# A change to a kernel

A Trainium2 kernel in raw Bass. Each change is traced through the code before it is run; then its result is given, and at the end why.

## The inputs

From the reference program:

~~~python
kernel_name = 'mk_conv_attn_hybrid_d2_conv_nchw256_r4_ddac19'
~~~

The reference program's inputs, by name, type and shape:

~~~text
x: float32 [4, 64, 56, 56]
L0_conv_w1c: float32 [32, 64]
L0_conv_b1c: float32 [32]
L0_conv_w2c: float32 [32, 64]
L0_conv_b2c: float32 [32]
L0_conv_w3c: float32 [64, 64]
L0_conv_b3c: float32 [64]
L0_conv_bn1_g: float32 [32]
L0_conv_bn1_b: float32 [32]
L0_conv_bn1_m: float32 [32]
L0_conv_bn1_v: float32 [32]
L0_conv_cw1: float32 [32, 32]
L0_conv_bn2_g: float32 [32]
L0_conv_bn2_b: float32 [32]
L0_conv_bn2_m: float32 [32]
L0_conv_bn2_v: float32 [32]
L0_conv_cw2: float32 [8, 32]
L0_conv_cw2_b: float32 [8]
L1_attn_att_w: float32 [192]
L1_attn_z_w: float32 [64, 128]
L1_attn_z_b: float32 [64]
L1_attn_r_w: float32 [64, 128]
L1_attn_r_b: float32 [64]
L1_attn_f_w: float32 [64, 128]
L1_attn_f_b: float32 [64]
L1_ffn_Wg: float32 [64, 8]
L1_ffn_bg: float32 [8]
L1_ffn_W1: float32 [8, 64, 256]
L1_ffn_b1: float32 [8, 256]
L1_ffn_W2: float32 [8, 256, 64]
L1_ffn_b2: float32 [8, 64]
~~~

## The kernel

This version passes the check below. Parts that the changes do not touch are left out, as marked.

~~~python
from contextlib import ExitStack
import numpy as np
import concourse.bass as bass
from concourse import mybir
F32 = mybir.dt.float32
F16 = mybir.dt.float16
ALU = mybir.AluOpType
ACT = mybir.ActivationFunctionType
AX = mybir.AxisListType
B, C, H, W = 4, 64, 56, 56
PIX = H * W
PAIRS = B // 2
# ... lines 13 to 15 left out
NH, SP = 8, 8
NQ = 4
ROWS = 8
CH = ROWS * W
NCH = H // ROWS
# ... lines 21 to 30 left out
    at, out = 0, {}
# ... lines 32 to 44 left out
        def sb(name, shape, dt=F32):
            return ctx.enter_context(nc.sbuf_tensor(name, shape, dt))
        def sem(name):
            return ctx.enter_context(nc.semaphore(name))
# ... lines 49 to 57 left out
        half = sb("cp_half", [128, 2])
# ... lines 59 to 77 left out
        def vec(name):
            a = CONV_COLS["vec"][0] + VEC[name]
            return cst[:, a:a + 1]
        def mat(name, i=0, n=128):
            a = CONV_COLS[name][0] + i * n
            return cst[:, a:a + n]
# ... lines 84 to 106 left out
                def link(ins):
                    n[0] += 1
                    ins.then_inc(dve, 1)
                    v.wait_ge(dve, n[0])
# ... lines 111 to 200 left out
def conv_main(nc, x, cst, front, win, x3_dram, x3_sent, conv_out, tres_in, last_in, early_added):
    with ExitStack() as ctx:
        def sb(name, shape, dt=F32):
            return ctx.enter_context(nc.sbuf_tensor(name, shape, dt))
        def psum(name, shape):
            return ctx.enter_context(nc.psum_tensor(name, shape, F32))
        def sem(name):
            return ctx.enter_context(nc.semaphore(name))
# ... lines 209 to 215 left out
        top = sb("cm_top", [128, 2, CH])
# ... lines 217 to 233 left out
        top_done = sem("cm_top_done")
# ... lines 235 to 250 left out
        LAST = STEPS - 1
# ... lines 252 to 254 left out
        def mat(name, n=128):
            a = CONV_COLS[name][0]
            return cst[:, a:a + n]
        def vec(name):
            a = CONV_COLS["vec"][0] + VEC[name]
            return cst[:, a:a + 1]
# ... lines 261 to 268 left out
        with nc.Block() as block:
# ... lines 270 to 387 left out
            def _(act):
# ... lines 389 to 392 left out
                def hidden(s):
# ... lines 394 to 397 left out
                    act.activation(hid[0:n, s % 2, :, :], ps_hid[0:n, :, 0:CH], ACT.Relu,
                                   bias=vec("t2")[0:n]).then_inc(hrelu_done, 1)
                def logits(s):
                    act.wait_ge(logit_done, s + 1)
                    act.activation(lg[:, s % RING, :], ps_lg[:, 0:CH], ACT.Identity,
                                   bias=lane_bias(s)).then_inc(logit_out, 1)
# ... lines 404 to 414 left out
                def sums_out(c):
# ... lines 416 to 419 left out
                    act.copy(cout[:, :, :], ps_acc[:, :, 0:CH]).then_inc(acc_out, 1)
                def place(c):
# ... lines 422 to 426 left out
                    for q in range(NQ):
                        part = slice(32 * q, 32 * q + 32)
                        ins = act.copy(rden_d[part, q, :], rden_q[part, :, :].rearrange("p h n -> p (h n)"))
                    ins.then_inc(rden_placed, 1)
                def widened(c):
# ... lines 432 to 434 left out
                    act.copy(rden[:, :], ps_lg[:, 0:CH]).then_inc(wide_out, 1)
# ... lines 436 to 455 left out
            def _(pe):
                def hidden(s):
# ... lines 458 to 461 left out
                    for q in range(n):
                        for b in range(B):
                            rows = slice(32 * b, 32 * b + 32)
                            ins = pe.matmul(ps_hid[32 * q:32 * q + 32, b, 0:CH], mat("cw1")[rows, 32 * b:32 * b + 32],
                                            diff[rows, s % ND, q, :], start=True, stop=True,
                                            tile_position=(32 * b, 32 * q))
                    ins.then_inc(hid_done, 1)
                def logits(s):
# ... lines 470 to 473 left out
                    if k < 2 and c >= 1:
                        pe.wait_ge(top_done, 2 * (c - 1) + k + 1)
# ... lines 476 to 481 left out
                def rotate(c, turn):
                    pe.wait_ge(run_done, min(N, (c + 1) * STEPS + turn))
                    if turn == 1:
                        pe.wait_ge(top_done, 2 * c + 1)
# ... lines 486 to 493 left out
                def sums(s, hs):
# ... lines 495 to 500 left out
                    for r in range(4):
                        ins = pe.matmul(ps_acc[32 * r:32 * r + 32, hs, 0:CH + EXT], mat("tap_in", 32),
                                        prod[:, hs, r, :], start=(k == 0), stop=(k == STEPS - 1),
                                        tile_position=(0, 32 * r))
# ... lines 505 to 521 left out
TT = 128
NT = -(-PIX // TT)
LAST = PIX - (NT - 1) * TT
GROUP = 4
NG = -(-NT // GROUP)
E, HID = 8, 256
HT = E * HID // 128
EP = E // 2
# ... lines 530 to 535 left out
TVEC = {n: i for i, n in enumerate(["keep", "one", "wa", "wb", "wc", "bz", "br", "bf"])}
# ... lines 537 to 540 left out
def columns_of(k):
    return slice(k * CH, (k + 1) * CH) if isinstance(k, int) else bass.ds(k * CH, CH)
def tile_tokens(n):
    return TT if n < NT - 1 else LAST
def group_tiles(g):
    return range(GROUP * g, min(NT, GROUP * (g + 1)))
def attention(nc, tok, tres, xa, xhat, xT, xs, vh, vl, wa, attn, early_added, last_in, t1_dram, in_t, rden_dram):
    with ExitStack() as ctx:
        def sb(name, shape, dt=F32):
            return ctx.enter_context(nc.sbuf_tensor(name, shape, dt))
        def psum(name, shape):
            return ctx.enter_context(nc.psum_tensor(name, shape, F32))
# ... lines 553 to 573 stand in the diff
        den = sb("at_den", [DP, DN])
        var = sb("at_var", [128, PAIRS, 2 * NT])
        rstd = sb("at_rstd", [128, PAIRS, 2 * NT])
        mhalf = sb("at_mhalf", [128, 2 * NT])
        flat = attn[:, :, :].rearrange("p b n -> p (b n)")
        sq = flat[:, 0:NT * 128].rearrange("p (n c) -> p n c", c=128)
        hi = [attn[:, B - PAIRS + t, :].bitcast(F16)[:, 0:PIX] for t in range(PAIRS)]
        lo = [attn[:, B - PAIRS + t, :].bitcast(F16)[:, PIX:2 * PIX] for t in range(PAIRS)]
        stage = flat[:, 0:2 * CH].rearrange("p (a n) -> p a n", a=2)
        moved_half = flat[:, 2 * CH:4 * CH].rearrange("p (a n) -> p a n", a=2)
        ps_s = psum("at_ps_s", [128, 2, 2, BANK])
        ps_m = psum("at_ps_m", [128, RB, BANK])
        ps_a = psum("at_ps_a", [128, BANK])
        SL = (NT + 1) // 2
# ... lines 588 to 595 stand in the diff
        turned_out = sem("at_turned_out")
        squared = sem("at_squared")
        var_done = sem("at_var_done")
# ... lines 599 to 603 left out
        hi_done = sem("at_hi_done")
# ... lines 605 to 607 left out
        spread = [sem(f"at_spread{b}") for b in range(B)]
        v_done = sem("at_v_done")
        vh_done = sem("at_vh_done")
        vl_done = sem("at_vl_done")
        rough_done = sem("at_rough_done")
        rough_max = sem("at_rough_max")
        top_done = sem("at_top_done")
        top_turned = sem("at_top_turned")
        top_half = sem("at_top_half")
        top_in = sem("at_top_in")
# ... lines 618 to 630 left out
        def mat(name, i=0, n=128):
            a = TOK_COLS[name][0] + i * n
            return tok[:, a:a + n]
        def vec(name):
# ... lines 635 to 661 stand in the diff
            return ps_m[:, g % 2, :] if t == 0 else ps_s[:, 0, g % 2, :]
        def back_bank(t, g):
            if t == 0:
                return ps_a if g % 2 else ps_m[:, RB - 1, :]
            return ps_s[:, 1, g % 2, :]
        def sum_rows(m):
            return slice(64, 128) if m % 2 == 0 else slice(0, 64)
        def group_rows(g):
            return tile_tokens(group_tiles(g)[-1])
        def group_columns(g):
            tiles = group_tiles(g)
            return slice(tiles[0] * TT, tiles[0] * TT + sum(tile_tokens(n) for n in tiles))
        def first_bank(k):
            return ps_s[:, k % 4 // 2, k % 2, 0:CH]
        with nc.Block() as block:
            @block.sync
            def _(sp):
                for t in range(PAIRS):
                    sp.wait_ge(early_added, t + 1)
                    sp.wait_ge(added, t + 1)
# ... lines 682 to 700 stand in the diff
                        sp.dma_start(halves[:, a, :],
                                     stage[64 * a + C - 1:64 * a + C, n % 2, :]
                                     .rearrange("p (a n) -> p a n", n=DN)).then_inc(gathered, 16)
# ... lines 704 to 710 left out
                    sp.dma_start(rden[:, :], rden_dram.broadcast_to([128, CH])).then_inc(rden_in, 16)
                stack(0)
                for i in range(B * NCH):
                    if i >= 2:
                        denominators(*divmod(i - 2, NCH), i - 2)
                    maxima(*divmod(i, NCH))
                    if i == 0:
                        stack(1)
                    if i == (B - 1) * NCH:
                        sp.wait_ge(score_done, 2 * NCH * SL)
# ... lines 721 to 731 stand in the diff
                        w = group_rows(g)
                        rows = slice(2 * GROUP * g, min(2 * NT, 2 * GROUP * (g + 1)))
                        pool.wait_ge(var_done, t * NG + g + 1)
                        pool.tensor_tensor(rstd[0:w, t, rows], var[0:w, t, rows], mhalf[0:w, rows],
                                           ALU.pow).then_inc(rstd_done, 1)
                def finish(m, k, n, par):
                    at = attn[sum_rows(m), 2 * (m // 2) + 1, columns_of(k)]
                    pool.wait_ge(divided, n + 2)
                    pool.wait_ge(half_in, (n + 1) * 16)
                    pool.tensor_tensor(at, stage[sum_rows(m), par, :], moved_half[sum_rows(m), par, :],
# ... lines 742 to 744 left out
                    pool.tensor_tensor(at, at, rden[sum_rows(m), :], ALU.mult).then_inc(divided, 1)
# ... lines 746 to 750 left out
            def _(pe):
                def turn(t, g):
# ... lines 753 to 762 left out
                    ins.then_inc(turned, 1)
                def turn_back(t, g):
# ... lines 765 to 767 left out
                    elif g >= 2:
                        pe.wait_ge(back_out, t * NG + g - 1)
                    for n in group_tiles(g):
                        w = tile_tokens(n)
                        ins = pe.transpose(back_bank(t, g)[:, (n % GROUP) * TT:(n % GROUP) * TT + w],
# ... lines 773 to 809 stand in the diff
                        if s == 0 and isinstance(n, int) and n == 0:
                            pe.wait_ge(prob_zero, 1)
                        elif s == 0:
                            pe.wait_ge(sums_out, n)
                        pe.wait_ge(exp_done, n * SL + s + 1)
# ... lines 815 to 870 stand in the diff
                            if s < NG:
# ... lines 872 to 889 stand in the diff
            @block.scalar
            def _(act):
                def query_half(b, k, u, bank):
# ... lines 893 to 899 stand in the diff
                    for s in range(SL):
                        if step != (0, 0):
                            n = i - 1
                            act.wait_ge(score_done, n * SL + s + 1)
                            if s == SL - 1 and step != (0, 1):
                                act.wait_ge(sum_done, n * SL)
                            elif NP <= s < SL - 1:
                                act.wait_ge(sum_done, n * SL + s - NP + 1)
                            elif s < NP and step != (0, 1):
                                act.wait_ge(sum_done, n * SL + s - NP)
# ... lines 910 to 922 left out
                def turn_out(t, g):
                    tiles = group_tiles(g)
                    w = group_rows(g)
                    here = slice(tiles[0], tiles[-1] + 1)
                    act.wait_ge(turned, t * NG + g + 1)
                    act.copy(xT[0:w, t, here, :].rearrange("p n c -> p (n c)"),
                             turn_bank(t, g)[0:w, 0:128 * len(tiles)])
                    if t > 0:
                        act.wait_ge(var_done, g + 1)
                    act.activation(sq[0:w, here, :].rearrange("p n c -> p (n c)"),
                                   turn_bank(t, g)[0:w, 0:128 * len(tiles)], ACT.Square).then_inc(turned_out, 1)
                def turn_back_out(t, g):
                    at = group_columns(g)
                    bank = back_bank(t, g)[:, 0:at.stop - at.start]
# ... lines 937 to 948 stand in the diff
                    if g >= 2:
                        turn_back_out(0, g - 2)
                act.wait_ge(ready, 1)
                for k in range(NCH):
                    query_half(0, k, k, first_bank(k))
                steps(act, body)
            @block.vector
            def _(v):
                n = [0]
                def link(ins):
                    n[0] += 1
                    ins.then_inc(chain, 1)
                    v.wait_ge(chain, n[0])
                def query_rest(b, k, u, bank):
                    v.wait_ge(vh_done, u + 1)
                    v.scalar_tensor_tensor(out=vl[:, b, columns_of(k)], in0=bank, scalar=vbias[:, :],
                                           in1=vh[:, b, columns_of(k)], op0=ALU.add,
                                           op1=ALU.subtract).then_inc(vl_done, 1)
                def rows(g):
                    return slice(2 * GROUP * g, min(2 * NT, 2 * GROUP * (g + 1)))
                def by_row(tile, g):
                    tiles = group_tiles(g)
# ... lines 971 to 975 left out
                def variance(t, g):
                    w = group_rows(g)
                    v.wait_ge(turned_out, t * NG + g + 1)
                    link(v.tensor_reduce(var[0:w, t, rows(g)], by_row(sq, g), AX.X, ALU.add))
                    v.tensor_scalar(var[0:w, t, rows(g)], var[0:w, t, rows(g)], 1.0 / C, EPS, ALU.mult,
                                    ALU.add).then_inc(var_done, 1)
                def normalize(t, g):
                    at = by_row(xT[:, t, :, :], g)
                    v.wait_ge(rstd_done, t * NG + g + 1)
                    v.tensor_tensor(at, at, rstd[0:group_rows(g), t, rows(g)].unsqueeze(2).broadcast_to(list(at.shape)),
                                    ALU.mult).then_inc(normed, 1)
                def lower(g):
                    at = group_columns(g)
                    v.wait_ge(hi_done, g + 1)
                    v.scalar_tensor_tensor(out=lo[0][:, at], in0=back_bank(0, g)[:, 0:at.stop - at.start],
                                           scalar=vec("keep"), in1=hi[0][:, at], op0=ALU.mult,
                                           op1=ALU.subtract).then_inc(split, 1)
                def second_half(t):
# ... lines 994 to 1005 stand in the diff
                        v.memset(xT[:, t, 0:NT - 1, c], 1.0)
                        ins = v.memset(xT[0:LAST, t, NT - 1:NT, c], 1.0)
                    return ins
# ... lines 1009 to 1022 stand in the diff
                for t in range(PAIRS):
                    add(t)
                for g in range(NG + 3):
                    if g < NG:
                        variance(0, g)
                    if 1 <= g <= NG:
# ... lines 1029 to 1036 stand in the diff
                def block_out(n, par):
                    v.wait_ge(sum_done, n * SL + SL)
                    v.wait_ge(divided, n + 1)
                    v.tensor_copy(stage[:, par, :], ps_a[:, 0:CH]).then_inc(sums_out, 1)
                def invert(n):
                    v.wait_ge(gathered, (n + 1) * 32)
# ... lines 1043 to 1083 stand in the diff
def gates_and_experts(nc, tok, ffn_c, wa, xhat, xT, attn, tres, in_t, t1_dram, out):
    with ExitStack() as ctx:
        def sb(name, shape, dt=F32):
            return ctx.enter_context(nc.sbuf_tensor(name, shape, dt))
        def sem(name):
            return ctx.enter_context(nc.semaphore(name))
        R = NT * 2
# ... lines 1091 to 1113 left out
        part = sb("ge_part", [128, EP, CH])
# ... lines 1115 to 1121 left out
        hi = [own16[t][:, 2, :] for t in range(PAIRS)]
        lo = [own16[t][:, 3, :] for t in range(PAIRS)]
# ... lines 1124 to 1158 left out
        turned = sem("ge_turned")
# ... lines 1160 to 1165 left out
        hi_done = sem("ge_hi_done")
# ... lines 1167 to 1186 left out
        def mat(name, i=0, n=128):
            cols, tile = (FFN_COLS, ffn) if name in FFN_COLS else (TOK_COLS, tok)
            a = cols[name][0] + i * n
            return tile[:, a:a + n]
        def vec(name):
            a = TOK_COLS["tvec"][0] + TVEC[name]
            return tok[:, a:a + 1]
# ... lines 1194 to 1200 left out
        def tokens_of(g):
            tiles = group_tiles(g)
# ... lines 1203 to 1214 left out
        with nc.Block() as block:
            @block.sync
            def _(sp):
                sp.dma_start(ffn[:, :], ffn_c).then_inc(ffn_in, 16)
                sp.dma_start(tres[:, 1, :], t1_dram[1]).then_inc(in_t[1], 16)
                def stack(t, p):
                    sp.wait_ge(split, t * NG + (4 if p == 0 else NG))
                    at = cut(p)
                    for i in range(2):
                        part_i = slice(64 * i, 64 * i + 64)
                        sp.dma_start(own16[t][0:64, i, at], hi[t][part_i, at]).then_inc(stacked[t][p], 16)
# ... lines 1226 to 1228 left out
                def body(b, k, u, before):
                    if (b, k) == (1, NCH - 2):
                        for p in range(2):
                            stack(1, p)
                    sp.wait_ge(res_done, u + 1)
                    i = b % 2
                    sp.dma_start(bass.AP(tensor=out.tensor, offset=b * C * PIX + k * CH, ap=[[PIX, C], [1, CH]]),
                                 tres[64 * i:64 * i + 64, b // 2, columns_of(k)]).then_inc(sent, 16)
# ... lines 1237 to 1481 left out
                def body(b, k, u, before):
                    for j in range(HT):
                        n = order(j // HP2)[j % HP2][0]
                        act.wait_ge(h_done, u * HT + j + 1)
                        if before or j >= NHB:
                            act.wait_ge(o_done, u * EP + j // HP2 - 1)
                        act.activation(hid[:, j % NHB, :], hidden_bank(j)[:, 0:CH], ACT.Gelu,
                                       bias=mat("b1", n, 1)).then_inc(gelu_done, 1)
                        if mixed(b, k):
                            aside(u, j)
# ... lines 1492 to 1494 left out
            def _(v):
                n_dve = [0]
                def link(ins):
                    n_dve[0] += 1
                    ins.then_inc(dve, 1)
                    v.wait_ge(dve, n_dve[0])
# ... lines 1501 to 1514 left out
                def variance(t, g):
                    w = group_rows(g)
                    v.wait_ge(turned_out, t * NG + g + 1)
                    link(v.tensor_reduce(var[0:w, rows_of(g)],
                                         squares(t, g).rearrange("p n (i c) -> p (n i) c", i=2), AX.X, ALU.add))
                    v.tensor_scalar(var[0:w, rows_of(g)], var[0:w, rows_of(g)], 1.0 / C, EPS, ALU.mult,
                                    ALU.add).then_inc(var_done, 1)
                def normalize(t, g):
                    at = by_row(xT[:, t, :, :], g)
                    v.wait_ge(rstd_done, t * NG + g + 1)
                    v.tensor_tensor(at, at, rstd[0:group_rows(g), rows_of(g)].unsqueeze(2).broadcast_to(list(at.shape)),
                                    ALU.mult).then_inc(normed, 1)
# ... lines 1527 to 1531 left out
                def biased(t):
                    v.wait_ge(logits_done, (t + 1) * NG)
                    for a, w in ((0, NT - 1), (NT - 1, NT)):
                        p = TT if a == 0 else LAST
                        bg = mat("bg", 0, 2 * E)[0:p].unsqueeze(1).broadcast_to([p, w - a, 2 * E])
                        ins = v.tensor_tensor(lg[0:p, 2 * a:2 * w, :].rearrange("p (n i) e -> p n (i e)", i=2),
# ... lines 1538 to 1628 left out
                def body(b, k, u, before):
                    for ep in range(EP):
                        v.wait_ge(wide_done, u * EP + ep + 1)
                        if before or ep >= 1:
                            v.wait_ge(part_done, u * EP + ep)
                        v.tensor_copy(wide[:, :], ps_w[:, 0:CH]).then_inc(wide_out, 1)
                        v.wait_ge(o_done, u * EP + ep + 1)
                        v.wait_ge(wide_out, u * EP + ep + 1)
                        if ep == 1 and before:
                            residual(*before, u - 1)
                        if before:
                            v.wait_ge(sum_done, u * 3)
                        v.scalar_tensor_tensor(out=part[:, ep, :], in0=out_bank(b, k, ep)[:, 0:CH], scalar=mat("b2", ep, 1),
                                               in1=wide[:, :], op0=ALU.add,
                                               op1=ALU.mult).then_inc(part_done, 1)
                        if mixed(b, k):
                            aside(u, ep)
# ... lines 1646 to 1681 left out
                def body(b, k, u, before):
                    for n in range(3):
                        pool.wait_ge(part_done, u * EP + n + 2)
                        if n == 2 and before:
                            pool.wait_ge(total_done, u)
                        if n > 0:
                            pool.wait_ge(sum_done, u * 3 + n)
                        out = total[:, n // 2, :]
                        pool.tensor_tensor(out, part[:, 0, :] if n == 0 else total[:, 0, :], part[:, n + 1, :],
                                           ALU.add).then_inc(sum_done, 1)
                        if mixed(b, k):
                            aside(u, n)
# ... lines 1694 to 1700 left out
        at = cols[name][0] + i * a.shape[1]
# ... lines 1702 to 1704 left out
    drop = np.eye(C, dtype=f)
    drop[C - 1, :] = -1.0
    drop[C - 1, C - 1] = 0.0
    put("drop", np.tile(drop, (2, 2)))
# ... lines 1709 to 1736 left out
    v[:, TVEC["keep"]] = np.tile(np.arange(C) < C - 1, 2)
    v[:, TVEC["one"]] = np.tile(np.arange(C) == C - 1, 2)
    a = w["L1_attn_att_w"]
    v[:, TVEC["wa"]] = np.tile(a[:C], 2)
    v[:C, TVEC["wb"]] = a[C:2 * C]
    v[:, TVEC["wc"]] = np.tile(a[2 * C:], 2)
# ... lines 1743 to 1752 left out
        def sb(name, shape):
            return whole.enter_context(nc.sbuf_tensor(name, shape, F32))
# ... lines 1755 to 1759 left out
        wa = sb("wa", [128, 3 * C])
# ... lines 1761 to 1773 left out
        xhat = second_window(win)
        with nc.sbuf_tensor("attn", [128, B, PIX], F32) as attn:
            with nc.sbuf_tensor("vh", [128, B, PIX], F16) as vh, nc.sbuf_tensor("vl", [128, B, PIX], F16) as vl:
# ... lines 1777 to 1784 left out
        at = CONV_COLS[name][0] + i * a.shape[1]
# ... lines 1786 to 1816 left out
    rows = {n: np.tile(w["L0_conv_" + s], B) for n, s in
            (("b1", "b1c"), ("b2", "b2c"), ("g1", "bn1_g"), ("t1", "bn1_b"), ("m1", "bn1_m"), ("v1", "bn1_v"),
             ("g2", "bn2_g"), ("t2", "bn2_b"), ("m2", "bn2_m"), ("v2", "bn2_v"))}
    for s, n in enumerate(("b3a", "b3b")):
        rows[n] = np.broadcast_to(b3[:, s].T, (B, 4, NH)).reshape(128)
# ... lines 1822 to 1841 left out
~~~

## The check

Each version is built for the chip and then run in the instruction-level simulator with its race detector on. The run must end, and the outputs must be finite and agree with the reference within bounds. A version can fail by a data race, a semaphore race, a deadlock, NaN or inf, wrong values, a read of memory that it has not written, or a refusal by the build. The simulator fills memory that was never written with NaN and refuses most reads of bytes that still belong to an earlier tile.

## Change 1, to the kernel above

~~~diff
--- before.py
+++ after.py
@@ -553,21 +553,24 @@
         def sem(name):
             return ctx.enter_context(nc.semaphore(name))
         QT = 4
-        MAXIMA = NT * NCH
-        LAST_ROUGH = 9
-        BLOCK_AT, INVERT_AT = 2, 4
+        HALF_KEYS = (NT - 1) // 2 * TT
+        KEYS = HALF_KEYS // 4
+        PARTS = 8
+        MAXIMA = NT * PARTS
+        SPREAD = 16 * 9
+        BLOCK_AT, INVERT_AT = 5, 13
         RB, TURN_BANK, PROJECT_BANK = 3, 1, 2
         BACK_AFTER = 3
-        TURN_AT, PROJECT_AT = 10, 11
+        PROJECT_AT = 11
         DP, DN = 16, CH // 16
         NP = 3
         prob = sb("at_prob", [128, NP, 2, CH])
         prob_last = sb("at_prob_last", [128, CH])
-        mpart = sb("at_mpart", [TT, QT, NCH])
+        mpart = sb("at_mpart", [TT, NT, PARTS])
         mtop = sb("at_mtop", [TT, QT])
         mrow = sb("at_mrow", [QT, TT], F16)
-        proj = sb("at_proj", [128, 128])
-        proj16 = sb("at_proj16", [128, 2, 2, C], F16)
+        proj = sb("at_proj", [128, C])
+        ones_row = sb("at_ones_row", [2, HALF_KEYS], F16)
         vbias = sb("at_vbias", [128, 1])
         rden = sb("at_rden", [128, CH])
         halves = sb("at_halves", [DP, 2, DN])
@@ -588,8 +591,7 @@
         LAG = 2
         folded = sem("at_folded")
         proj_set = sem("at_proj_set")
-        proj_folded = sem("at_proj_folded")
-        proj_split = sem("at_proj_split")
+        ones_set = sem("at_ones_set")
         added = sem("at_added")
         stored = [sem(f"at_stored{t}") for t in range(PAIRS)]
         turned = sem("at_turned")
@@ -635,27 +637,45 @@
             a = TOK_COLS["tvec"][0] + TVEC[name]
             return tok[:, a:a + 1]
         def tiles(s):
-            return range(2 * s, min(NT, 2 * s + 2))
+            return (s, s + (NT - 1) // 2) if s < SL - 1 else (NT - 1,)
         def prob_of(s):
             return prob_last[:, :].unsqueeze(1) if s == SL - 1 else prob[:, s % NP, :, :]
         def steps(eng, body):
             assert NCH % 2 == 1
             for b in range(B):
-                first = b * MAXIMA
-                two = (QT + QT - 1) * NCH
-                body(b, 0, b * NCH, b % 2, first)
-                body(b, 1, b * NCH + 1, (b + 1) % 2, first + QT * NCH)
+                body(b, 0, b * NCH, b % 2)
+                body(b, 1, b * NCH + 1, (b + 1) % 2)
                 with eng.Fori(0, (NCH - 3) // 2) as pair:
-                    body(b, pair * 2 + 2, pair * 2 + 2 + b * NCH, b % 2, pair * two + (first + two))
-                    body(b, pair * 2 + 3, pair * 2 + 3 + b * NCH, (b + 1) % 2, pair * two + (first + two + QT * NCH))
-                body(b, NCH - 1, (b + 1) * NCH - 1, b % 2, first + MAXIMA - QT * NCH)
-            body(B, 0, B * NCH, B % 2, None)
+                    body(b, pair * 2 + 2, pair * 2 + 2 + b * NCH, b % 2)
+                    body(b, pair * 2 + 3, pair * 2 + 3 + b * NCH, (b + 1) % 2)
+                body(b, NCH - 1, (b + 1) * NCH - 1, b % 2)
+            body(B, 0, B * NCH, B % 2)
         def query_tiles(b, par):
             return QT if (b + par) % 2 == 0 else QT - 1
-        def query_rows(q, a):
-            return LAST if isinstance(q, int) and q == NCH - 1 and a == QT - 1 else TT
-        def slot_of(e, b, par):
-            return min(LAST_ROUGH, e // (query_tiles(b, par) - 1))
+        def plain_steps(body):
+            for b in range(B):
+                for q in range(NCH):
+                    body(b, q, b * NCH + q, (b + q) % 2)
+            body(B, 0, B * NCH, B % 2)
+        def rough_range(b, q):
+            if b == B:
+                return range(0)
+            first = QT * PARTS
+            per = (MAXIMA - first) // (NCH - 1)
+            return range(first + per * (q - 1) if q else 0, first + per * q)
+        def top_tiles(q):
+            first = -(-q * CH // TT)
+            return range(first, min(NT, -(-(q + 1) * CH // TT)))
+        def rough_places(b, q):
+            at = [(s, p) for s in range(SL) for p in ((0, 2) if s % 2 == 0 else (0,))]
+            count = len(rough_range(b, q))
+            return {place: range(j, j + 2) for place, j in zip(at, range(0, count, 2))}
+        def query_rows(a):
+            return LAST if a == NT - 1 else TT
+        def rough_columns(e):
+            return KEYS + LAST if e % PARTS == PARTS - 2 else KEYS
+        def turn_at(q):
+            return 10 if q else 11
         def before(b, q, n):
             return (b - 1, NCH + q - n) if isinstance(q, int) and q < n else (b, q - n)
         def turn_bank(t, g):
@@ -682,19 +702,35 @@
                     sp.dma_start(t1_dram[t], tres[:, t, :]).then_inc(stored[t], 16)
                 def stack(t):
                     sp.wait_ge(stored[t], 16)
+                    sp.wait_ge(ones_set, 1)
+                    sp.wait_ge(turned, (t + 1) * NG)
+                    for i in range(2):
+                        for row in (C - 1, 2 * C - 1):
+                            sp.dma_start(xs[row:row + 1, 2 * t + i, 0:HALF_KEYS],
+                                         ones_row[0:1, :]).then_inc(spread[2 * t + i], 16)
+                        sp.dma_start(xs[C - 1:C, 2 * t + i, 2 * HALF_KEYS:PIX],
+                                     ones_row[0:1, 0:LAST]).then_inc(spread[2 * t + i], 16)
                     sp.wait_ge(split, NG + t)
+                    tail = slice(2 * HALF_KEYS, PIX)
                     for i in range(2):
-                        part = slice(64 * i, 64 * i + 64)
-                        sp.dma_start(xs[0:64, 2 * t + i, :], hi[t][part, :]).then_inc(spread[2 * t + i], 16)
-                        sp.dma_start(xs[64:128, 2 * t + i, :], lo[t][part, :]).then_inc(spread[2 * t + i], 16)
+                        b = 2 * t + i
+                        for half in range(2):
+                            keys = slice(half * HALF_KEYS, (half + 1) * HALF_KEYS)
+                            sp.dma_start(xs[64 * half:64 * half + C - 1, b, 0:HALF_KEYS],
+                                         hi[t][64 * i:64 * i + C - 1, keys]).then_inc(spread[b], 16)
+                            sp.dma_start(xs[64 * half:64 * half + 64, b, HALF_KEYS:2 * HALF_KEYS],
+                                         lo[t][64 * i:64 * i + 64, keys]).then_inc(spread[b], 16)
+                        sp.dma_start(xs[0:C - 1, b, tail], hi[t][64 * i:64 * i + C - 1, tail]).then_inc(spread[b], 16)
+                        sp.dma_start(xs[64:128, b, tail], lo[t][64 * i:64 * i + 64, tail]).then_inc(spread[b], 16)
                 def maxima(b, q):
                     sp.wait_ge(top_half, q + (b * NCH + 1))
                     at = q * CH + C * (q % 2)
                     whole = QT - 1 if q % 2 or q == NCH - 1 else QT
-                    sp.dma_start(vh[127:128, b, at:at + whole * TT].rearrange("p (a t) -> p a t", t=TT),
-                                 mrow[0:whole, :]).then_inc(top_in, 16)
-                    if q == NCH - 1:
-                        sp.dma_start(vh[127:128, b, PIX - LAST:PIX], mrow[whole:QT, 0:LAST]).then_inc(top_in, 16)
+                    for row in (C - 1, 2 * C - 1):
+                        sp.dma_start(vl[row:row + 1, b, at:at + whole * TT].rearrange("p (a t) -> p a t", t=TT),
+                                     mrow[0:whole, :]).then_inc(top_in, 16)
+                        if q == NCH - 1:
+                            sp.dma_start(vl[row:row + 1, b, PIX - LAST:PIX], mrow[whole:QT, 0:LAST]).then_inc(top_in, 16)
                 def denominators(m, k, n):
                     sp.wait_ge(sums_out, n + 1)
                     for a in range(2):
@@ -721,11 +757,12 @@
                         sp.dma_start(tres[:, 0, :], t1_dram[0]).then_inc(in_t[0], 16)
                 for i in range(B * NCH - 2, B * NCH):
                     denominators(*divmod(i, NCH), i)
-                sp.wait_ge(top_in, 16 * (B * NCH + B))
+                sp.wait_ge(top_in, 32 * (B * NCH + B))
                 sp.wait_ge(rden_in, 16 * B * NCH)
             @block.gpsimd
             def _(pool):
                 pool.memset(mhalf[:, :], -0.5).then_inc(mhalf_set, 1)
+                pool.memset(ones_row[:, :], 1.0).then_inc(ones_set, 1)
                 pool.wait_ge(mhalf_set, 1)
                 for t in range(PAIRS):
                     for g in range(NG):
@@ -773,37 +810,46 @@
                                            xT[0:w, t, n, :], mat("ident")[0:w, 0:w])
                     ins.then_inc(back, 1)
                 def project(b, k, bank):
-                    if b == 0:
-                        pe.matmul(bank, proj[:, :], xhat[:, 0, columns_of(k)],
-                                  start=True, stop=True).then_inc(v_done, 1)
-                        return
-                    for h in range(2):
-                        ins = pe.matmul(bank, proj16[:, h, :, :].rearrange("p d c -> p (d c)"), xs[:, b, columns_of(k)],
-                                        start=(h == 0), stop=(h == 1))
+                    image = slice(64 * (b % 2), 64 * (b % 2) + 64)
+                    for copy in range(2):
+                        ins = pe.matmul(bank[64 * copy:64 * copy + 64, :], proj[image, :], xhat[image, b // 2, columns_of(k)],
+                                        start=True, stop=True, tile_position=(64 * (b % 2), 64 * copy))
                     ins.then_inc(v_done, 1)
-                def rough_scores(b, q, i, par, base, e):
-                    a, kb = divmod(e, NCH)
-                    begin = b == 0 and isinstance(q, int) and q == 0
-                    if e >= RB:
-                        pe.wait_ge(rough_max, base + (e - RB + 1))
-                    elif e == TURN_BANK and not begin:
+                def rough_scores(b, q, i, j):
+                    e = rough_range(b, q)[j]
+                    a, part = divmod(e, PARTS)
+                    kb, half = divmod(part, 2)
+                    if j >= RB:
+                        pe.wait_ge(rough_max, b * MAXIMA + e - RB + 1)
+                    elif j == TURN_BANK and i > 0:
                         pe.wait_ge(top_half, i)
-                    elif e == PROJECT_BANK and not begin and before(b, q, 1)[0] in range(B - 1):
+                    elif j == PROJECT_BANK and i > 0 and before(b, q, 1)[0] < B - 1:
                         pe.wait_ge(vl_done, i + NCH)
-                    start = q * CH + (a * TT + (0 if query_tiles(b, par) == QT else C))
-                    w = query_rows(q, a)
-                    queries = slice(start, start + w) if isinstance(q, int) else bass.ds(start, w)
-                    pe.matmul(ps_m[0:w, e % RB, 0:CH], vh[:, b, queries], xs[:, b, kb * CH:(kb + 1) * CH],
-                              start=True, stop=True).then_inc(rough_done, 1)
-                def scores(m, k, n, par, s, a):
-                    if a == 0 and s < SL - 1 and not (isinstance(n, int) and n == 0 and s < 2):
+                    w = query_rows(a)
+                    rows = slice(64 * half, 64 * half + 64)
+                    queries = vh[rows, b, a * TT:a * TT + w]
+                    ins = pe.matmul(ps_m[0:w, j % RB, 0:KEYS], queries, xs[rows, b, kb * KEYS:(kb + 1) * KEYS],
+                                    start=True, stop=True, tile_position=(64 * half, 0))
+                    if part == PARTS - 2:
+                        ins = pe.matmul(ps_m[0:w, j % RB, KEYS:KEYS + LAST], queries, xs[rows, b, 2 * HALF_KEYS:PIX],
+                                        start=True, stop=True, tile_position=(64 * half, 0))
+                    ins.then_inc(rough_done, 1)
+                def scores(m, k, n, par, s, part):
+                    if part == 0 and s < SL - 1 and not (n == 0 and s < 2):
                         pe.wait_ge(exp_done, n * SL + s - 1)
-                    t = tiles(s)[a]
-                    w = tile_tokens(t)
-                    for h, half in enumerate((vh, vl)):
-                        ins = pe.matmul(ps_s[0:w, (s + par) % 2, a, 0:CH], xs[:, m, t * TT:t * TT + w],
-                                        half[:, m, columns_of(k)], start=(h == 0), stop=(h == 1))
-                    if a == len(tiles(s)) - 1:
+                    bank = ps_s[:, (s + par) % 2, :, 0:CH]
+                    if s == SL - 1:
+                        half = vl if part else vh
+                        ins = pe.matmul(bank[0:LAST, 0, :], xs[:, m, 2 * HALF_KEYS:PIX], half[:, m, columns_of(k)],
+                                        start=(part == 0), stop=(part == 1))
+                    else:
+                        for h, half in enumerate((vh, vl)):
+                            for a in range(2):
+                                rows = slice(64 * a, 64 * a + 64)
+                                at = part * HALF_KEYS + s * TT
+                                ins = pe.matmul(bank[:, a, :], xs[rows, m, at:at + TT], half[rows, m, columns_of(k)],
+                                                start=(part + h == 0), stop=(part + h == 2), tile_position=(64 * a, 0))
+                    if part == 1:
                         ins.then_inc(score_done, 1)
                 def sums(m, n, s, a):
                     if a == 0:
@@ -815,56 +861,52 @@
                     t = tiles(s)[a]
                     i = m % 2
                     ins = pe.matmul(ps_a[64 * a:64 * a + 64, 0:CH], xT[:, m // 2, t, 64 * i:64 * i + 64],
-                                    prob_of(s)[:, a, :], start=(t < 2), stop=(t >= NT - 2), tile_position=(0, 64 * a))
+                                    prob_of(s)[:, a, :], start=(s == 0), stop=(s + a == SL - 1), tile_position=(0, 64 * a))
                     if a == len(tiles(s)) - 1:
                         ins.then_inc(sum_done, 1)
                 pe.matmul(ps_s[:, 0, 0, 0:3 * C], mat("drop"), mat("wa", 0, 3 * C), start=True, stop=True)
                 pe.matmul(ps_s[:, 0, 1, 0:1], mat("drop"), vec("wb"), start=True, stop=True).then_inc(folded, 1)
                 for g in range(NG + 2):
-                    if g == 2:
-                        pe.wait_ge(proj_set, 1)
-                        pe.matmul(ps_s[:, 1, 0, 0:C], mat("drop"), proj[:, 0:C], start=True,
-                                  stop=True).then_inc(proj_folded, 1)
                     if g < NG:
                         turn(0, g)
                     if g >= 2:
                         turn_back(0, g - 2)
                 pe.wait_ge(ready, 1)
+                pe.wait_ge(proj_set, 1)
                 pe.wait_ge(back_out, NG)
                 for k in range(NCH):
                     if k >= 4:
                         pe.wait_ge(vl_done, k - 3)
                     project(0, k, first_bank(k))
                 pe.wait_ge(vh_done, NCH)
-                def body(b, q, i, par, base):
-                    step = (b, q) if isinstance(q, int) else None
+                def body(b, q, i, par):
                     m, k = before(b, q, 1)
                     late = before(b, q, 2)[0]
-                    attend = step != (0, 0)
-                    ro = query_tiles(b, par) * NCH if b < B else 0
-                    if step == (0, 1):
+                    attend = i > 0
+                    places = rough_places(b, q)
+                    def rough(place):
+                        for j in places.get(place, ()):
+                            rough_scores(b, q, i, j)
+                    if i == 1:
                         pe.wait_ge(back_out, PAIRS * NG)
-                    if b < B and isinstance(q, int) and q == 0:
-                        pe.wait_ge(spread[b], 32)
+                    if b < B and q == 0:
+                        pe.wait_ge(spread[b], SPREAD)
                     for s in range(SL):
-                        rough = [e for e in range(ro) if slot_of(e, b, par) == s]
                         if attend and s >= LAG + 1 and (s % 2 == 1 or s == SL - 1):
                             for back in range(s - LAG - s % 2, s - LAG + 1):
                                 for a in range(len(tiles(back))):
                                     sums(m, i - 1, back, a)
-                        elif attend and s == 1 and step != (0, 1):
+                        elif attend and s == 1 and i > 1:
                             for back in range(SL - LAG, SL):
                                 for a in range(len(tiles(back))):
                                     sums(late, i - 2, back, a)
-                        if rough:
-                            rough_scores(b, q, i, par, base, rough[0])
-                        for a in range(2):
-                            if attend and a < len(tiles(s)):
-                                if s == 0 and a == 0:
-                                    pe.wait_ge(top_in, i * 16 + 16 * b)
-                                scores(m, k, i - 1, 1 - par, s, a)
-                            if a + 1 < len(rough):
-                                rough_scores(b, q, i, par, base, rough[a + 1])
+                        rough((s, 0))
+                        for part in range(2):
+                            if attend:
+                                if s == 0 and part == 0:
+                                    pe.wait_ge(top_in, 32 * (i + m))
+                                scores(m, k, i - 1, 1 - par, s, part)
+                            rough((s, part + 1))
                         if not attend:
                             if s == 0:
                                 pe.wait_ge(vl_done, NCH)
@@ -872,18 +914,15 @@
                                 turn(1, s)
                             if 0 <= s - BACK_AFTER < NG:
                                 turn_back(1, s - BACK_AFTER)
-                        if s == TURN_AT and b < B:
+                        if b < B and s == turn_at(q):
+                            count = len(top_tiles(q))
                             pe.wait_ge(top_done, i + 1)
-                            pe.transpose(ps_m[0:ro // NCH, TURN_BANK, 0:TT], mtop[:, 0:ro // NCH],
+                            pe.transpose(ps_m[0:count, TURN_BANK, 0:TT], mtop[:, 0:count],
                                          mat("ident")).then_inc(top_turned, 1)
                         if s == PROJECT_AT and b < B - 1:
-                            pe.wait_ge(rough_max, base + ro)
-                            if step == (0, 0):
-                                pe.wait_ge(proj_split, 1)
-                            if isinstance(q, int) and q == 0:
-                                pe.wait_ge(spread[b + 1], 32)
+                            pe.wait_ge(rough_max, b * MAXIMA + rough_range(b, q).stop)
                             project(b + 1, q, ps_m[:, PROJECT_BANK, 0:CH])
-                steps(pe, body)
+                plain_steps(body)
                 for s in range(SL - LAG, SL):
                     for a in range(len(tiles(s))):
                         sums(B - 1, B * NCH - 1, s, a)
@@ -893,7 +932,7 @@
                     act.wait_ge(v_done, u + 1)
                     act.activation(vh[:, b, columns_of(k)], bank, ACT.Identity,
                                    bias=vbias[:, :]).then_inc(vh_done, 1)
-                def body(b, q, i, par, base):
+                def body(b, q, i, par):
                     step = (b, q) if isinstance(q, int) else None
                     if step == (0, 1):
                         act.wait_ge(ready, 2)
@@ -937,12 +976,10 @@
                     act.wait_ge(back, t * NG + g + 1)
                     act.copy(xhat[:, t, at], bank).then_inc(back_out, 1)
                     if t == 0:
-                        act.activation(hi[t][:, at], bank, ACT.Identity, bias=vec("one"),
-                                       scale=vec("keep")).then_inc(hi_done, 1)
+                        act.activation(hi[t][:, at], bank, ACT.Identity, scale=vec("keep")).then_inc(hi_done, 1)
                 def first_half(t):
                     act.wait_ge(back_out, (t + 1) * NG)
-                    act.activation(hi[t], xhat[:, t, :], ACT.Identity, bias=vec("one"),
-                                   scale=vec("keep")).then_inc(hi_done, 1)
+                    act.activation(hi[t], xhat[:, t, :], ACT.Identity, scale=vec("keep")).then_inc(hi_done, 1)
                 for g in range(NG + 2):
                     if g < NG:
                         turn_out(0, g)
@@ -994,12 +1031,6 @@
                     v.wait_ge(hi_done, NG + t)
                     v.scalar_tensor_tensor(out=lo[t], in0=xhat[:, t, :], scalar=vec("keep"), in1=hi[t],
                                            op0=ALU.mult, op1=ALU.subtract).then_inc(split, 1)
-                def split_projection():
-                    v.wait_ge(proj_folded, 1)
-                    both = ps_s[:, 1, 0, 0:C].unsqueeze(1).broadcast_to([128, 2, C])
-                    link(v.tensor_copy(proj16[:, 0, :, :], both))
-                    link(v.tensor_tensor(proj16[:, 1, :, :], both, proj16[:, 0, :, :], ALU.subtract))
-                    v.memset(proj16[:, :, 1, C - 1:C], 0.0).then_inc(proj_split, 1)
                 def ones(t):
                     v.wait_ge(back, (t + 1) * NG)
                     for c in (C - 1, 2 * C - 1):
@@ -1009,14 +1040,9 @@
                 for t in range(PAIRS):
                     link(v.memset(xT[LAST:128, t, NT - 1, :], 0.0))
                 v.memset(prob_last[:, :], 0.0).then_inc(prob_zero, 1)
-                v.memset(mpart[64:128, QT - 1, :], 0.0)
-                link(v.memset(proj[:, :], 0.0))
-                low = slice(0, 64)
-                for d in range(2):
-                    ins = v.tensor_scalar(proj[low, 64 * d:64 * d + 64], mat("drop")[low, 0:64],
-                                          vec("wc")[low], None, ALU.mult)
-                link(ins)
-                v.tensor_copy(proj[low, 63:64], vec("wa")[low]).then_inc(proj_set, 1)
+                v.memset(mpart[64:128, NT - 1, :], 0.0)
+                link(v.tensor_scalar(proj[:, :], mat("drop")[:, 0:C], vec("wc"), None, ALU.mult))
+                v.tensor_copy(proj[:, C - 1:C], vec("wa")).then_inc(proj_set, 1)
                 v.wait_ge(folded, 1)
                 v.tensor_copy(wa[:, :], ps_s[:, 0, 0, 0:3 * C])
                 v.tensor_copy(vbias[:, :], ps_s[:, 0, 1, 0:1]).then_inc(ready, 1)
@@ -1029,8 +1055,6 @@
                         normalize(0, g - 1)
                     if g >= 3:
                         lower(g - 3)
-                    if g == 3:
-                        split_projection()
                 for k in range(NCH):
                     query_rest(0, k, k, first_bank(k))
                 ones(0)
@@ -1043,41 +1067,42 @@
                     v.tensor_tensor(den[:, :], halves[:, 0, :], halves[:, 1, :], ALU.add).then_inc(den_summed, 1)
                     v.wait_ge(den_summed, n + 1)
                     v.reciprocal(den[:, :], den[:, :]).then_inc(inverted, 1)
-                def body(b, q, i, par, base):
-                    step = (b, q) if isinstance(q, int) else None
-                    count = query_tiles(b, par) if b < B else 0
-                    per = max(1, count - 1)
-                    block_at, invert_at = per * BLOCK_AT, per * INVERT_AT + 2
-                    for e in range(count * NCH if b < B else QT * NCH):
-                        a, kb = divmod(e, NCH)
-                        if b < B:
-                            w = query_rows(q, a)
-                            v.wait_ge(rough_done, base + (e + 1))
-                            v.tensor_reduce(mpart[0:w, a, kb:kb + 1], ps_m[0:w, e % RB, 0:CH],
+                def body(b, q, i, par):
+                    chunk = rough_range(b, q)
+                    for j in range(QT * PARTS):
+                        if j < len(chunk):
+                            e = chunk[j]
+                            a, part = divmod(e, PARTS)
+                            w = query_rows(a)
+                            v.wait_ge(rough_done, b * MAXIMA + e + 1)
+                            v.tensor_reduce(mpart[0:w, a, part:part + 1], ps_m[0:w, j % RB, 0:rough_columns(e)],
                                             AX.X, ALU.max).then_inc(rough_max, 1)
-                        if step == (0, 0) and e % per == per - 1:
-                            if e // per < NG:
-                                variance(1, e // per)
-                            if 1 <= e // per <= NG:
-                                normalize(1, e // per - 1)
-                        if e == block_at and step not in ((0, 0), (0, 1)):
+                        if i == 0 and j % 3 == 2:
+                            if j // 3 < NG:
+                                variance(1, j // 3)
+                            if 1 <= j // 3 <= NG:
+                                normalize(1, j // 3 - 1)
+                        if j == BLOCK_AT and i > 1:
                             block_out(i - 2, par)
-                        if e == invert_at and step == (0, 1):
+                        if j == INVERT_AT and i == 1:
                             second_half(1)
-                        if e == invert_at and step not in ((0, 0), (0, 1)):
+                        if j == INVERT_AT and i > 1:
                             invert(i - 2)
-                    if step == (0, 0):
+                    if i == 0:
                         ones(1).then_inc(ready, 1)
                     if b < B:
-                        v.wait_ge(rough_max, base + count * NCH)
-                        v.tensor_reduce(mtop[:, 0:count], mpart[:, 0:count, :], AX.X, ALU.max).then_inc(top_done, 1)
+                        top = top_tiles(q)
+                        count = len(top)
+                        v.wait_ge(rough_max, b * MAXIMA + chunk.stop)
+                        v.tensor_reduce(mtop[:, 0:count], mpart[:, top.start:top.stop, :], AX.X, ALU.max).then_inc(top_done, 1)
                         v.wait_ge(top_turned, i + 1)
-                        if step != (0, 0):
-                            v.wait_ge(top_in, i * 16 + 16 * b)
-                        v.tensor_copy(mrow[0:count, :], ps_m[0:count, TURN_BANK, 0:TT]).then_inc(top_half, 1)
+                        if i > 0:
+                            v.wait_ge(top_in, 32 * (i + b))
+                        v.tensor_scalar(mrow[0:count, :], ps_m[0:count, TURN_BANK, 0:TT], -1.0, None,
+                                        ALU.mult).then_inc(top_half, 1)
                     if b < B - 1:
                         query_rest(b + 1, q, i + NCH, ps_m[:, PROJECT_BANK, 0:CH])
-                steps(v, body)
+                plain_steps(body)
                 last = B * NCH - 1
                 block_out(last, last % 2)
                 invert(last)
~~~

### Trace

1. Hunks in order.
- Constants: HALF_KEYS = 1536, KEYS = 384, PARTS = 8, MAXIMA = 200, SPREAD = 144. `mpart` becomes [128, 25, 8], `proj` [128, 64]. `ones_row` is new, `proj16` is removed.
- Semaphores: `proj_folded` and `proj_split` go, `ones_set` arrives.
- Helpers: `tiles(s)` pairs s with s+12. `plain_steps`, `rough_range`, `top_tiles`, `rough_places` and `turn_at` are new.
- sync: `stack` lays out `xs` by key halves. `maxima` writes `vl` rows 63 and 127 instead of `vh` row 127. The `top_in` step doubles.
- gpsimd: one memset of `ones_row`.
- tensor: `project`, `rough_scores`, `scores`, `sums` and the body are rewritten.
- scalar: the bias "one" is dropped from `hi`.
- vector: the projection split is removed, `proj` is built directly, the body is renumbered, `mrow` is negated.

2. Does `spread` reach SPREAD? For each image, `stack` issues 2 ones rows, 1 tail ones row, 4 half copies and 2 tail copies: 9 DMAs, 144. The wait `pe.wait_ge(spread[b], SPREAD)` takes the full count, so all nine have landed.

3. Is all of `xs` written? Columns 0:1536: rows 0..62 and 64..126 from `hi`, rows 63 and 127 ones. Columns 1536:3072: both 64-row halves from `lo`. Tail: rows 0..62 `hi`, row 63 one, rows 64..127 `lo`. No byte is missed. With scale "keep", row 63 of `hi` is 0, so row 63 of `lo` is 0 as well.

4. Is the arithmetic right? Row 63 of the scores gives vh63 + vl63, with vl63 overwritten by the negated maximum from `-1.0, None, ALU.mult`. Formerly the -1 came from the `lo` row under bias "one". The lost residual of row 63 is the same for every key of a query and cancels in the softmax. The sign agrees.

5. Rough ranges. q=0: e 0..31, tiles 0..3, as `top_tiles(0)` needs. Each later q takes 28: q=1 ends at 60 and needs tiles 4..6 (below 56). q=3 ends at 116 and needs below 112. q=6 ends at 200 and needs tile 24. Every maximum exists before `mtop`. The reuse wait `b * MAXIMA + e - RB + 1` covers maximum e-3, the last user of the bank. `mpart[64:128, NT - 1, :]` is memset for the short tile.

6. Does the rough work end before the transpose? q=0 has 16 places, the last at (10, 0), and `turn_at(0)` is 11. Other q have 14, the last at (8, 2), with the turn at 10. The turn waits `top_done`, which follows the reads of bank 1. The projection bank is guarded by `rough_max`, and its next use at j=2 by `vl_done`.

7. Row tiles and banks. `scores` sends row tile 0 to bank a=0 and row tile 64 to bank a=1. The Trainium skill's PSUM page warns against different row tiles in one bank at once, and these stay apart. Start holds at part+h = 0, stop at part+h = 2. `sums` starts at s=0 for both column tiles and stops at s=12 for a=0 and s=11 for a=1. `project` uses one row tile and two column tiles. Nothing is wrong there.

8. Does `project(1, 0)` read ready data at i=0? It reads `xhat[64:128, 0]`, covered by `pe.wait_ge(back_out, NG)`. Images 2 and 3 are projected from i=7 on, after `pe.wait_ge(back_out, PAIRS * NG)` at i=1.

9. DMA over `vl` against the DVE write of the same rows: PE waits `vl_done` (NCH at i=0, i+NCH at j=2 later) before the rough work that feeds `top_half`. So the DVE write of that image's `vl` precedes the maxima DMA.

10. Now the readers of those rows. `maxima(b, q)` adds 2 x 16 = 32 to `top_in` for q < 6. For q = 6 it issues four DMAs, row 63 whole, row 63 tail, row 127 whole, row 127 tail: 64. After all steps before (b, q) the total is 32 * (i + b), since b images have paid their extra 32. The final wait `32 * (B * NCH + B)` = 1024 agrees.
PE waits `pe.wait_ge(top_in, 32 * (i + m))`, with m from `before(b, q, 1)`. For q >= 1, m = b: full. For i=1: 32, full. For i=6: 192, full.
For (1, 0), i=7: `before` gives (0, 6), so m = 0 and the wait is 224. The total owed is 6 * 32 + 64 = 256. The wait is 32 short, where the removed wait `i * 16 + 16 * b` used b and counted everything.

11. Does something else order those two missing DMAs ahead of the reads? On PE before that point in body(1, 0): `spread[1]`, issued much earlier, and rough j=0 and 1, with `top_half` >= 7. That increment is the `mrow` copy, which precedes the DMAs rather than following them. The vector wait `32 * (i + b)` = 256 comes only at the end of step 7, after PE's first scores. SP issues on, without PE depending on it. The sums at s=1 come later. The printed lines show no other wait that orders them ahead of the reads.

12. What is read: `scores(0, 6, 6, ...)` with s=0, part=0 takes `vl[rows, 0, columns_of(6)]` = columns 2688:3136, for rows 0:64 and 64:128. Of the four DMAs into rows 63 and 127 of exactly those columns, two may still be in flight. If they finish in issue order, row 127 is the one unfinished. The Trainium skill's DMA page says that DMAs are not ordered against each other and that only the full increment shows that data has landed. The same shortage recurs at (2, 0), (3, 0) and (4, 0): in the last, 992 against 1024.

13. Deadlock check: SP blocks in `stack(1)` for `split`, which `second_half(1)` gives at i=1, j=13. That step needs only maxima(0, 0), already issued. `block_out` at j=5 needs the sums that PE issues at s=1 before rough j=4. No cycle appears in steps 0 to 7. The space growth is near 3 KB, and the total cannot be formed.

14. Weighing. The certain fault is the wait short by 32 at q = 0: PE reads `vl` rows that unfinished DMAs write, with nothing ordering them. The short wait could also be named as a semaphore race, since two of four DMA increments can meet it. Wrong values would be a consequence only. The forecast is that the race detector reports a data race on `vl` between a maxima DMA and the score matmul at step 7.

Verdict before the run: it fails with a data race (chance of passing: 5 in 100).

### Result

The version failed with a semaphore race.

~~~text
SemaphoreRace: PE (I-8245) waits for semaphore $181 at_top_in >= 224, which can be met by SP (I-6243) (incremented it to 208), SP (I-6244) (incremented it to 224) and also by SP (I-6245) (incremented it to 240), SP (I-6246) (incremented it to 256): on hardware the wait may pass after either.
~~~

## Trying a fix

Step 10 found this fault: PE's `at_top_in >= 224` is `32 * (7 + 0)`, met by the increments to 208 and 224, while those to 240 and 256 also belong to `maxima(0, 6)`. The wait must count b completed images, `32 * (i + b)`.

~~~diff
--- before.py
+++ after.py
@@ -905,5 +905,5 @@
                             if attend:
                                 if s == 0 and part == 0:
-                                    pe.wait_ge(top_in, 32 * (i + m))
+                                    pe.wait_ge(top_in, 32 * (i + b))
                                 scores(m, k, i - 1, 1 - par, s, part)
                             rough((s, part + 1))
~~~

At (1, 0) the wait becomes 256, and at (4, 0) it becomes 1024, each the full total of the maxima issued. Later increments follow vector's wait for `32 * (i + b)`, through `top_half`, so none can stand in. No deadlock is added: `maxima(0, 6)` needs only `top_half` 7, given in step 6. Space is unchanged. What remains is that this stop hid a fault in later steps or in the values. Chance of passing: 86 in 100.

The patched version passed the check.

The run confirms that the full count closes the fault: the check passes with one line changed, and it was not run on a chip. The same line serves the later image boundaries (2, 0), (3, 0) and (4, 0), and no other printed `top_in` wait needs mending. The patch cures without excess order: for q >= 1 m equals b. It gives up no part of the change. The try's sentence that `maxima(0, 6)` needs only `top_half` 7 is too narrow: SP first passes `denominators(0, 4, 4)`, part of which is left out. The faulty wait for 224 already needed two of the four DMAs of `maxima(0, 6)`, though, and SP issues the other two with no wait between, so the larger count adds no deadlock.

## Why change 1 failed

The rule behind the message is this: a wait for at least a count races with an increment that it did not count, when that increment can stand in for one that it counted and is ordered neither after the wait nor after the increments that the wait counted. The four DMAs of `maxima(0, 6)` are unordered among themselves and SP does not wait for PE's wait before it issues them, so a threshold in the middle of them does not say which rows have landed. Before the change, `i * 16 + 16 * b` gave 128 at i = 7, the full count owed by then.

The result on a chip can be wrong: the Trainium skill's DMA page says that only the full count on the semaphore shows that a DMA's data has landed. The score matmuls could read `vl` rows 63 or 127 of columns 2688:3136 before the maxima land. No run on a chip shows it.

The trace in hindsight. Steps 10 to 12 found the short wait, and their numbers recount correctly. The wrong step is 14: "The forecast is that the race detector reports a data race on `vl`". It assumed that the unordered read would be reported under its consequence, although the same step noted that "two of four DMA increments can meet it".

The threshold in the middle of four increments on one semaphore was already on the page in step 10. The wait also comes before the score matmul that would make the bad access. The rule on ambiguous waits therefore decided the class.

Step 11 was right that the vector wait `32 * (i + b)` comes too late to help. Its b-form showed the correct count beside the faulty one, and the patched version uses it.

To carry over. When a wait's threshold is reworked over DMAs that share a semaphore, total the increments owed at each wait, the steps that issue extra DMAs included. A threshold that falls among several unordered DMA increments is a semaphore race where the increments it does not count are ordered neither after the wait nor after those it counts, even where it also exposes stale data.
